# A change to a kernel

A Trainium2 kernel in raw Bass. Each change is traced through the code before it is run; then its result is given, and at the end why.

## The inputs

The reference program's inputs, by name, type and shape:

~~~text
x: float32 [4, 512, 256]
ctx_1024: float32 [4, 512, 256]
g_xattn: float32 [2]
g_ffn: float32 [2]
L0_xattn_wq: float32 [256, 256]
L0_xattn_bq: float32 [256]
L0_xattn_wk: float32 [256, 256]
L0_xattn_bk: float32 [256]
L0_xattn_wv: float32 [256, 256]
L0_xattn_bv: float32 [256]
L0_xattn_wo: float32 [256, 256]
L0_xattn_bo: float32 [256]
L0_xattn_pos_bias: float32 [512, 512]
L0_xattn_gamma: float32 [256]
L0_xattn_beta: float32 [256]
L0_xattn_w1: float32 [256, 1024]
L0_xattn_b1: float32 [1024]
L0_xattn_w2: float32 [1024, 256]
L0_xattn_b2: float32 [256]
L0_ffn_w_router: float32 [8, 256]
L0_ffn_w1_stack: float32 [8, 256, 256]
L0_ffn_w2_stack: float32 [8, 256, 256]
L0_ffn_ws1: float32 [512, 256]
L0_ffn_ws2: float32 [256, 512]
L1_xattn_Wq: float32 [256, 256]
L1_xattn_Wk: float32 [256, 256]
L1_xattn_Wv: float32 [256, 256]
L1_xattn_gru_wih: float32 [768, 256]
L1_xattn_gru_whh: float32 [768, 256]
L1_xattn_gru_bih: float32 [768]
L1_xattn_gru_bhh: float32 [768]
L1_xattn_slot_norm_w: float32 [256]
L1_xattn_input_norm_w: float32 [256]
L1_ffn_router_w: float32 [8, 256]
L1_ffn_gate_w: float32 [8, 256, 512]
L1_ffn_gate_b: float32 [8, 512]
L1_ffn_up_w: float32 [8, 256, 512]
L1_ffn_up_b: float32 [8, 512]
L1_ffn_down_w: float32 [8, 512, 256]
L1_ffn_down_b: float32 [8, 256]
~~~

## The kernel

This version passes the check below. Parts that the changes do not touch are left out, as marked.

~~~python
from contextlib import ExitStack
import numpy as np
import concourse.bass as bass
from concourse import mybir
from concourse.alu_op_type import AluOpType as ALU
P = 128
F32 = mybir.dt.float32
F32R = mybir.dt.float32r
BF16 = mybir.dt.bfloat16
I32 = mybir.dt.int32
U32 = mybir.dt.uint32
ACT = mybir.ActivationFunctionType
AX = mybir.AxisListType.X
B, T, D = 4, 512, 256
TT = T // P
C = D // P
# ... lines 17 to 24 left out
G = 256
CAP = B * T + G
NG = B * T * 2 // G + E
XROWS = E * CAP + 2 * G
ITERS = 3
PAIRS = B // 2
ORDER_A = {
    "pe": "turn0 turn1 qk0 qk1 v0 v1 den0 num0 den1 attn0 num1 attn1 aT0 hid0 aT1 hid1 ffn0 ffn1 "
# ... lines 33 to 56 stand in the diff
COLS = {}
for _name, _n in (("bq", C), ("bk", C), ("bv", C), ("gamma", C), ("beta", C), ("b1", HC), ("w_in", C), ("w_slot", C),
                  ("bih", 3 * C), ("bhh", 3 * C), ("gate_b", E * F2 // P), ("up_b", E * F2 // P)):
    _at = sum(n for _, n in COLS.values())
    COLS[_name] = (_at, _n)
NCOLS = sum(n for _, n in COLS.values())
ROWS = {"bo": 0, "gamma": D, "beta": 2 * D, "b2": 3 * D, "g": 4 * D}
NROWS = 4 * D + 4
def build(nc, x, ctx_in, cols, rows, wq, wk, wv, wo, pos_bias, w1, w2, router1, m1_w1, m1_w2, ws1, ws2,
          Wq, Wk, Wv, wih, whh, router2, gate_w, up_w, down_w, down_b, out):
    top = ExitStack()
    with top:
        def sb(name, shape, dt=F32, where=None):
            return (where or top).enter_context(nc.sbuf_tensor(name, shape, dt))
        sems = {}
        def sem(name):
            if name not in sems:
                sems[name] = top.enter_context(nc.semaphore(name))
            return sems[name]
        x_base = nc.dram_tensor("x_base", (2, B, T, D), F32, kind="Internal").ap()
# ... lines 77 to 97 left out
        dest = [sb(f"dest{m}", [P, B, TT, 2], I32) for m in range(2)]
        share = [sb(f"share{m}", [P, B, TT, 2]) for m in range(2)]
        carry = sb("carry", [P, TT + 1, E])
        expert_of = sb("expert_of", [P, B, TT, 2])
        source = sb("source", [P, B, TT, 2], I32)
        table = [sb(f"table{m}", [1, 64], I32) for m in range(2)]
        tfi = sb("tfi", [P, 2, E], I32)
        two = range(2)
        X = [sb(f"X{h}", [P, TT, D]) for h in two]
        EMB = [sb(f"EMB{h}", [P, TT, D]) for h in two]
        S0 = [sb(f"S0{h}", [P, C, T]) for h in two]
        S1 = [sb(f"S1{h}", [P, TT, D]) for h in two]
        S2 = [sb(f"S2{h}", [P, TT, D]) for h in two]
        HB = [sb(f"HB{h}", [P, HC, T]) for h in two]
        RT = [sb(f"RT{h}", [P, 2, C, T], F32R) for h in two]
        st6 = [sb(f"st6{h}", [P, TT, 6]) for h in two]
# ... lines 114 to 119 stand in the diff
        rbf = [sb(f"rbf{h}", [P, 2, TT, E], BF16) for h in two]
        ONCE = {"act": ("tanh_g", "hbq", "w3_hi", "ew", "gt_hi", "hbg"),
                "dve": ("w3_split", "bb", "g1", "be1", "row_max", "wmax", "ewT", "gt_lo", "gbias"),
                "pe": ("ewT_ps", "gt_ps")}
        def once(ins, name):
            who = next(k for k in ONCE if name in ONCE[k])
            ins.then_inc(sem(f"{who}_once"), 1)
        def after(eng, name):
            who = next(k for k in ONCE if name in ONCE[k])
            eng.wait_ge(sem(f"{who}_once"), ONCE[who].index(name) + 1)
# ... lines 130 to 160 left out
        def moe_buffers(m, f):
# ... lines 162 to 167 left out
            w.split = [sb(f"split{m}{i}", [P, 2, w.cols], F32R, st) for i in two]
# ... lines 169 to 175 left out
        part_m[0].close()
        part_a.close()
        part_c = ExitStack()
        VW = sb("VW", [P, 2, C, D], F32R, part_c)
        GT = sb("GT", [P, 2, C, D], F32R, part_c)
        WIH = sb("WIH", [P, 2, C, 3 * D], F32R, part_c)
        WHH = sb("WHH", [P, 2, C, 3 * D], F32R, part_c)
        KK = [sb(f"KK{h}", [P, 2, C, T], F32R, part_c) for h in two]
# ... lines 184 to 190 stand in the diff
        CN = [sb(f"CN{h}", [P, TT, D], F32, part_c) for h in two]
        raw_wih = HB[0][:, 0:3, :].rearrange("p a b -> p (a b)").rearrange("p (c o) -> p c o", c=C)
        raw_wv = HB[0][:, 3, :].rearrange("p (c o) -> p c o", c=C)
        raw_whh = HB[1][:, 0:3, :].rearrange("p a b -> p (a b)").rearrange("p (c o) -> p c o", c=C)
        raw_q = HB[1][:, 3, :].rearrange("p (c o) -> p c o", c=C)
        raw_k = HB[1][:, 4, :].rearrange("p (c o) -> p c o", c=C)
        rows_h = [HB[h][:, 4:8, :].rearrange("p a b -> p (a b)").rearrange("p (k j d) -> p k j d", k=2, d=D) for h in two]
        def gate_slot(h, d, k):
            if d == 0:
                return HB[h][:, 4 + k]
            return (S1[h][:, 0:2].rearrange("p j d -> p (j d)"), S1[h][:, 2:4].rearrange("p j d -> p (j d)"), S0[h][:, 0], S0[h][:, 1])[k]
        part_c.close()
        moe_buffers(1, F2)
        DB = sb("DB", [P, E, D], F32, part_m[1])
        hbg = sb("hbg", [P, E * F2 // P], F32, part_m[1])
        part_m[1].close()
        pairs = [(pair, 2 * pair + h, h) for pair in range(PAIRS) for h in two]
        of_pair = [[(n, h) for p_, n, h in pairs if p_ == pair] for pair in range(PAIRS)]
        def stages_a(engine):
            for pair in range(PAIRS):
# ... lines 211 to 217 stand in the diff
            def one(item, pair, it):
                stage, h = item[:-1], int(item[-1])
                if stage[0] == "+":
                    stage, it = stage[1:], it + 1
                elif stage[0] == ">":
                    stage, pair, it = stage[1:], pair + 1, 0
                elif stage[0] == "!":
                    stage, it = stage[1:], it if it == ITERS - 1 else ITERS
                elif ":" in stage:
                    when, stage = stage.split(":")
                    pair, it = (pair + 1, 0) if (pair, it) == (0, int(when)) else (PAIRS, 0)
                if pair < PAIRS and it < ITERS:
                    yield stage, 2 * pair + h, h % 2, it, (pair * ITERS + it) * 2 + h
            for item in before.split():
                yield from one(item, 0, 0)
            for pair in range(PAIRS):
                for it in range(ITERS):
                    for item in each.split():
                        yield from one(item, pair, it)
                for item in behind.split():
                    yield from one(item, pair, ITERS - 1)
        def slot_count(n, it):
            return n // 2 * (ITERS + 1) + it + 1
        def split_count(n, it):
            return n // 2 * ITERS + it + 1
# ... lines 243 to 252 stand in the diff
            return slice(at, at + P)
        def down_weights(m, w, f):
            at = w.ups * C * w.fc * P + f * D
            return slice(at, at + D)
        def expert_sources(m, e):
            srcs = (m1_w1, m1_w2) if m == 0 else (gate_w, up_w, down_w)
            at = 0
            for src in srcs:
# ... lines 261 to 264 left out
        def bounds(eng, m, e):
            return (eng.value_load(table[m][0:1, e:e + 1], min_val=0, max_val=NG - 1),
                    eng.value_load(table[m][0:1, E + e:E + e + 1], min_val=1, max_val=NG))
# ... lines 268 to 280 left out
        def attention_weights(sp):
            for h in two:
                sp.wait_ge(sem(f"x_out{h}"), 16 * PAIRS)
            for dst, src in ((raw_wv, Wv), (raw_q, Wq), (raw_k, Wk), (raw_wih, wih), (raw_whh, whh)):
                sp.dma_start(dst, src.rearrange("(c p) o -> p c o", p=P)).then_inc(sem("cw_raw"), 16)
        def group_in(sp, m, t):
            r = sp.value_load(table[m][0:1, bass.ds(t + 2 * E, 1)], min_val=0, max_val=XROWS - G)
            sp.dma_start(moe[m].xg[:], routed[m][bass.ds(r, G), :].rearrange("(a p) d -> p a d", p=P)).then_inc(sem(f"m{m}_xg"), 16)
        def first_group_in(sp, m):
            sp.wait_ge(sem(f"m{m}_table"), 1)
            for e in range(E):
                r = sp.value_load(table[m][0:1, 2 * E + 32 + e:2 * E + 33 + e], min_val=0, max_val=XROWS - G)
# ... lines 293 to 295 left out
            for h in two:
                sp.wait_ge(sem(f"scattered{h}"), 16 * 2 * TT * PAIRS * (m + 1))
# ... lines 298 to 316 left out
        def weights_hi(pool, m, e):
            w = moe[m]
            if e >= 2:
                done = pool.value_load(table[m][0:1, e - 1:e], min_val=1, max_val=NG - 1)
# ... lines 321 to 360 left out
        def moe_dve(dve, m):
# ... lines 362 to 367 left out
            for e in range(E):
                lo, hi = bounds(dve, m, e)
                with dve.Fori(lo, hi) as t:
                    for f in range(w.fc):
                        dve.wait_ge(sem(f"m{m}_act"), t * w.fc + f + 1)
                        a = w.act[:, f % 2]
                        if m == 0:
                            dve.scalar_tensor_tensor(out=w.h[:, f], in0=PS[:, f, 0:G], scalar=0.0, in1=a[:, 0],
                                                     op0=ALU.max, op1=ALU.mult).then_inc(sem(f"m{m}_h"), 1)
                        else:
                            dve.scalar_tensor_tensor(out=a[:, 0], in0=a[:, 0], scalar=1.0, in1=a[:, 1],
                                                     op0=ALU.add, op1=ALU.mult).then_inc(sem(f"m{m}_silu"), 1)
                            dve.wait_ge(sem(f"m{m}_silu"), t * w.fc + f + 1)
                            dve.scalar_tensor_tensor(out=w.h[:, f], in0=PS[:, f, G:2 * G], scalar=col("up_b", e * w.fc + f),
                                                     in1=a[:, 0], op0=ALU.add, op1=ALU.mult).then_inc(sem(f"m{m}_h"), 1)
# ... lines 383 to 434 left out
        def table_dve(dve, m, step, chained):
# ... lines 436 to 459 left out
            step(dve.tensor_tensor(tf[:, 6].rearrange("p (t e) -> p t e", e=E), past, tf[:, 1, 0:E].unsqueeze(1).to_broadcast(shape), ALU.mult))
# ... lines 461 to 464 left out
            step(dve.tensor_scalar(tf[:, 5, 0:32], tf[:, 5, 0:32], float(CAP), None, ALU.mult))
            chained()
            step(dve.scalar_tensor_tensor(out=tf[:, 5, 96:128], in0=tf[:, 5, 64:96], scalar=float(G), in1=tf[:, 5, 0:32], op0=ALU.mult, op1=ALU.add))
            chained()
            step(dve.tensor_copy(table[m][:, 2 * E + 32:3 * E + 32], tf[0:1, 7, 0:E]))
            step(dve.tensor_copy(table[m][:, 0:E], tf[0:1, 3, 0:E]))
            step(dve.tensor_copy(table[m][:, E:2 * E], tf[0:1, 2, 0:E]))
            dve.tensor_copy(table[m][:, 2 * E:2 * E + 32], tf[0:1, 5, 96:128]).then_inc(sem(f"m{m}_table"), 1)
            step(dve.scalar_tensor_tensor(out=tf[:, 0, 0:E], in0=tf[:, 3, 0:E], scalar=float(G), in1=ebase[:], op0=ALU.mult, op1=ALU.subtract))
            which = tf[:, 4].rearrange("p (q e) -> p q e", e=E)
            shape = [P, B * TT * 2, E]
# ... lines 476 to 478 left out
            step(dve.tensor_tensor(which, which, tf[:, 0, 0:E].unsqueeze(1).to_broadcast(shape), ALU.mult))
            chained()
            step(dve.tensor_reduce(tf[:, 1, 0:B * TT * 2], which, AX, ALU.add))
            chained()
            dve.tensor_tensor(source[:].rearrange("p n j k -> p (n j k)"), tf[:, 1, 0:B * TT * 2],
# ... lines 484 to 486 left out
        def _(sp):
            sp.dma_start(rowv[:], rows.partition_broadcast(P)).then_inc(sem("const_in"), 16)
            sp.dma_start(colv[:], cols).then_inc(sem("const_in"), 16)
            def load_next(n):
# ... lines 491 to 493 left out
                sp.dma_start(NC[:], ctx_in[n].rearrange("(j p) d -> p j d", p=P)).then_inc(sem("next_in"), 16)
            def load_residual(n, h):
                if n >= 2:
                    sp.wait_ge(sem(f"x_out{h}"), 16 * (n // 2))
                sp.dma_start(X[h][:], x[n].rearrange("(j p) d -> p j d", p=P)).then_inc(sem(f"x_in{h}"), 16)
# ... lines 499 to 504 left out
            sp.dma_start(S2[0][:].rearrange("p j d -> p (j d)").rearrange("p (c o) -> p c o", c=C), ws1.rearrange("(c p) o -> p c o", p=P)).then_inc(sem("w1_in"), 16)
# ... lines 506 to 511 left out
            for m in two:
# ... lines 513 to 516 left out
                sp.dma_start(outputs.rearrange("(k p q) d -> k p q d", k=3, p=P)[k],
                             zeros[:].unsqueeze(1).to_broadcast([P, NG * G // P // 3, D]))\
                  .then_inc(sem("outputs_filled"), 16)
            for n in two:
                load_residual(n, n)
            raw_in(sp, 0, 0)
            for stage, n, h in stages_a("sp"):
                if stage == "in":
# ... lines 525 to 530 stand in the diff
                    if n + 2 < B:
                        load_residual(n + 2, h)
                    if n == 1:
                        raw_in(sp, 0, 1)
            moe_sp(sp, 0, attention_weights)
            for pair in range(PAIRS):
# ... lines 537 to 543 stand in the diff
                    raw_in(sp, 1, 0)
                for n, h in of_pair[pair]:
                    sp.wait_ge(sem("batch_c"), n + 1)
                    sp.dma_start(x_base[1, n].rearrange("(j p) d -> p j d", p=P), X[h][:]).then_inc(sem(f"x_out{h}"), 16)
            for h in two:
                sp.wait_ge(sem(f"x_out{h}"), 16 * 2 * PAIRS)
            sp.dma_start(DB[:], down_b.rearrange("e d -> (e d)").partition_broadcast(P).rearrange("p (e d) -> p e d", d=D)).then_inc(sem("db_in"), 16)
            first_group_in(sp, 1)
            moe_sp(sp, 1, lambda sp: raw_in(sp, 1, 1))
            for pair in range(PAIRS):
                for n, h in of_pair[pair]:
                    if pair:
                        sp.wait_ge(sem(f"x_out{h}"), 16 * (2 * PAIRS + pair))
                    sp.dma_start(X[h][:], x_base[1, n].rearrange("(j p) d -> p j d", p=P)).then_inc(sem(f"x_in{h}"), 16)
                for n, h in of_pair[pair]:
                    sp.wait_ge(sem("combined"), B + n + 1)
                    sp.dma_start(out[n].rearrange("(j p) d -> p j d", p=P), X[h][:]).then_inc(sem(f"x_out{h}"), 16)
            for h in two:
                sp.wait_ge(sem(f"x_out{h}"), 16 * 3 * PAIRS)
        @block.gpsimd
        def _(pool):
# ... lines 565 to 579 left out
            ln = [0]
            def power(h):
                ln[0] += 1
                pool.wait_ge(sem("var_ready"), ln[0])
                pool.tensor_tensor(rstd[h][:], ve[h][:], minus_half[:], ALU.pow).then_inc(sem("rstd_ready"), 1)
            def scatter(m, n, h):
                pool.wait_ge(sem("dest"), m * B + n + 1)
                for j in range(TT):
                    for kk in range(2):
                        pool.indirect_dma_start(out=routed[m], out_offset=bass.IndirectOffsetOnAxis(ap=dest[m][:, n, j, kk:kk + 1], axis=0),
                                                in_=S2[h][:, j], in_offset=None).then_inc(sem(f"scattered{h}"), 16)
            for h in two:
# ... lines 592 to 601 left out
            raw_ws1 = S2[0][:].rearrange("p j d -> p (j d)").rearrange("p (c o) -> p c o", c=C)
            raw_r = [HB[1][:, 7, m * C * E:(m + 1) * C * E].rearrange("p (c o) -> p c o", c=C) for m in two]
            split = [(raw_r[0], rw[0][:], rw[1][:]), (raw_r[1], rw[2][:], rw[3][:]),
                     (raw_w1, W1[:, 0], W1[:, 1]), (raw_ws1, WS1[:, 0], WS1[:, 1])]
            for raw, hi, lo in split:
                pool.tensor_copy(hi, raw).then_inc(sem("pool_c"), 1)
            for k, (raw, hi, lo) in enumerate(split):
                pool.wait_ge(sem("pool_c"), 13 + k + 1)
                pool.tensor_tensor(lo, raw, hi.bitcast(F32), ALU.subtract).then_inc(sem("w1_split"), 1)
            for stage, n, h in stages_a("pool"):
                if stage == "in":
                    power(h)
# ... lines 614 to 620 stand in the diff
                    if n == 0:
                        after(pool, "be1")
                    pool.tensor_tensor(S1[h][:], S2[h][:], tiles(row("gamma")), ALU.mult).then_inc(sem("atok"), 1)
                    pool.wait_ge(sem("atok"), 2 * n + 1)
                    pool.tensor_tensor(S1[h][:], S1[h][:], tiles(bb[:]), ALU.add).then_inc(sem("atok"), 1)
                    pool.wait_ge(sem(f"x_in{h}"), 16 * (n // 2 + 1))
                    pool.tensor_tensor(X[h][:], X[h][:], tiles(be1[:]), ALU.add).then_inc(sem("xbeta"), 1)
                elif stage == "ffn":
# ... lines 629 to 635 left out
            pool.wait_ge(sem("batch_a"), B)
# ... lines 637 to 645 left out
            def all_stored(m):
                pool.wait_ge(sem("source"), m + 1)
                total = pool.value_load(table[m][0:1, 2 * E - 1:2 * E], min_val=1, max_val=NG)
# ... lines 649 to 653 left out
            for stage, n, h, it, q in stages_c("pool"):
                if stage == "gather":
                    if n == 1:
                        after(pool, "gt_ps")
# ... lines 658 to 660 left out
                elif stage in ("slots", "ctx", "ve"):
# ... lines 662 to 671 left out
                elif stage == "scatter":
                    if n == B - 2:
                        pool.wait_ge(sem("batch_c"), B)
# ... lines 675 to 681 left out
            for pair in range(PAIRS):
                for n, h in of_pair[pair]:
                    if pair:
                        pool.wait_ge(sem("combined"), B + n - 1)
                    gather(1, n, h)
        @block.scalar
        def _(act):
            for m in two:
# ... lines 690 to 697 left out
            def turned_hi(m, n, h):
                act.wait_ge(sem("xnT_ps"), m * B + n + 1)
                act.activation(RT[h][:, 0], banks(h, 2), ACT.Copy).then_inc(sem("xnT_hi"), 1)
            def route_exp(m, n, h):
                act.wait_ge(sem("rt_sub"), m * B + n + 1)
                act.activation(RTM[h][:, 1], RTM[h][:, 0], ACT.Exp).then_inc(sem("rt_exp"), 1)
            for stage, n, h in stages_a("act"):
# ... lines 705 to 707 left out
                elif stage == "qk":
                    if n == 0:
                        after(act, "wmax")
# ... lines 711 to 713 left out
                        after(act, "hbq")
                        after(act, "ewT_ps")
# ... lines 716 to 722 left out
                    for c in range(C):
                        ins = act.activation(S0[h][:, c], bank(h, 2 + c), ACT.Exp, bias=kb[h][:, 1, c:c + 1])
# ... lines 725 to 728 left out
                elif stage == "aT":
                    act.wait_ge(sem("aT_ps"), n + 1)
                    for c in range(C):
                        act.activation(RT[h][:, 0, c], bank(h, 2 + c), ACT.Identity, bias=col("beta", c), scale=col("gamma", c))
                        act.activation(S0[h][:, c], bank(h, 2 + c), ACT.Identity, bias=col("beta", c), scale=col("gamma", c))\
# ... lines 734 to 750 left out
            after(act, "gt_ps")
            once(act.activation(GT[:, 0], PS[:, 7, :].rearrange("p (c o) -> p c o", c=C), ACT.Copy), "gt_hi")
            for stage, n, h, it, q in stages_c("act"):
                if stage == "ctxT":
                    act.wait_ge(sem("inT_ps"), B + n + 1)
                    for c in range(C):
                        act.activation(S0[h][:, c], bank(h, c), ACT.Copy, scale=col("w_in", c))
                        ins = act.activation(RT[h][:, 0, c], bank(h, c), ACT.Copy, scale=col("w_in", c))
                    ins.then_inc(sem("inT_hi"), 1)
                elif stage == "slotT":
                    act.wait_ge(sem("aT_ps"), B + n + 1)
                    act.activation(HT[h][:], banks(h, 2), ACT.Copy).then_inc(sem(f"slot_new{h}"), 1)
                    act.activation(HTS[h][:, 0], banks(h, 2), ACT.Copy).then_inc(sem(f"slot_hi{h}"), 1)
                elif stage == "kk":
                    act.wait_ge(sem("kk_ps"), n + 1)
                    act.wait_ge(sem("inT_lo"), B + n + 1)
                    for c in range(C):
                        act.activation(S0[h][:, c], bank(h, c), ACT.Copy, scale=col("w_slot", c))
                        ins = act.activation(KK[h][:, 0, c], bank(h, c), ACT.Copy, scale=col("w_slot", c))
                    ins.then_inc(sem("kk_hi"), 1)
                elif stage == "v":
                    act.wait_ge(sem("v_ps"), B + n + 1)
                    act.activation(EMB[h][:], token_banks(h, 2), ACT.Copy).then_inc(sem("v_out"), 1)
                elif stage == "sq":
# ... lines 775 to 777 left out
                    act.activation(S0[h][:], HT[h][:], ACT.Square).then_inc(sem("slot_sq"), 1)
                elif stage == "sn":
                    act.wait_ge(sem("sn"), q + 1)
                    act.activation(RT[h][:, 0], S0[h][:], ACT.Copy).then_inc(sem("sn_hi"), 1)
                elif stage in ("expA", "expB"):
                    if q == 0:
                        act.wait_ge(sem("cw_lo"), 3)
                    for j in (0, 1) if stage == "expA" else (2, 3):
                        act.wait_ge(sem("smax"), TT * q + j + 1)
                        act.activation(HB[h][:, j], bank(h, j), ACT.Exp, bias=SM[h][:, 1, j:j + 1], scale=1.0 / 16,
                                       accum_out=SM[h][:, 2, j:j + 1]).then_inc(sem("sexp"), 1)
# ... lines 789 to 818 left out
            after(act, "hbg")
            moe_act(act, 1)
        @block.vector
        def _(dve):
            k = [0]
            def step(ins):
                k[0] += 1
                ins.then_inc(sem("dve_step"), 1)
            def chained():
                dve.wait_ge(sem("dve_step"), k[0])
            ln = [0]
            def normalise(h, src, dst, eps, final):
                for j in range(TT):
                    ins = dve.bn_stats(st6[h][:, j], src[:, j])
                step(ins)
                chained()
                for j in range(TT):
                    ins = dve.bn_aggr(mv[h][:, j], st6[h][:, j])
                step(ins)
                chained()
                dve.tensor_scalar(ve[h][:], mv[h][:, :, 1], eps, None, ALU.add).then_inc(sem("var_ready"), 1)
                ln[0] += 1
                dve.wait_ge(sem("rstd_ready"), ln[0])
                for j in range(TT):
                    ins = dve.tensor_scalar(dst[:, j], src[:, j], mv[h][:, j, 0:1], rstd[h][:, j:j + 1], ALU.subtract, ALU.mult)
# ... lines 844 to 846 left out
            def choose(m, n, h, eps, gate):
                R = RTM[h]
                lg = bank(h, 0)[:, 0:TT * E].rearrange("p (j e) -> p j e", e=E)
                q = m * B + n
# ... lines 851 to 859 left out
                step(dve.tensor_tensor(R[:, 1], R[:, 1], R[:, 7, :, 2:3].to_broadcast([P, TT, E]), ALU.mult))
# ... lines 861 to 887 left out
                step(dve.tensor_scalar(R[:, 7, :, 6], R[:, 7, :, 5], tanh_g[:, gate:gate + 1], None, ALU.mult))
                chained()
                step(dve.tensor_tensor(share[m][:, n], R[:, 2, :, 0:2], R[:, 7, :, 6:7].to_broadcast([P, TT, 2]), ALU.mult))
                dve.wait_ge(sem("chosen"), q + 1)
                step(dve.tensor_copy(carry[:, 0], carry[:, TT]))
            def place(m, n, h):
                R = RTM[h]
                q = m * B + n
# ... lines 896 to 899 left out
                for kk in range(2):
                    step(dve.tensor_tensor(R[:, 4 + kk], R[:, 4 + kk], R[:, 0], ALU.mult))
# ... lines 902 to 905 left out
            def turned_lo(m, n, h):
                dve.wait_ge(sem("xnT_hi"), m * B + n + 1)
                lo_part(h, banks(h, 2), "xnT_lo")
            def embed(n, h):
# ... lines 910 to 913 left out
                normalise(h, NX, S1[h], 1e-5, step)
                chained()
                dve.tensor_tensor(EMB[h][:], S1[h][:], NC[:], ALU.add).then_inc(sem("emb"), 1)
            dve.wait_ge(sem("pool_c"), 11)
            for h in two:
                embed(h, h)
            after(dve, "w3_hi")
            once(dve.tensor_tensor(W3[:, 1].rearrange("p w c o -> p w (c o)"), HB[1][:, 0:3, :],
                                   W3[:, 0].rearrange("p w c o -> p w (c o)").bitcast(F32), ALU.subtract), "w3_split")
            after(dve, "tanh_g")
# ... lines 924 to 929 stand in the diff
                elif stage == "turn":
                    dve.wait_ge(sem("inT_hi"), n + 1)
                    lo_part(h, banks(h, 0), "inT_lo")
                elif stage == "qk":
                    if n == 0:
                        dve.wait_ge(sem("pool_c"), 13)
                        once(dve.tensor_reduce(wmax[:], HB[0][:, 0:TT, :], AX, ALU.max), "row_max")
                        after(dve, "row_max")
                        once(dve.tensor_scalar(wmax[:], wmax[:], -1.0, None, ALU.mult), "wmax")
                        after(dve, "ewT_ps")
# ... lines 940 to 947 left out
                    step(dve.tensor_scalar(HB[h][:, 6:8], HB[h][:, 6:8], 0.5, 0.5, ALU.mult, ALU.add))
                elif stage == "v":
                    dve.wait_ge(sem("v_ps"), n + 1)
                    dve.wait_ge(sem("ek"), n + 1)
                    dve.tensor_tensor(HB[h][:, 2:4], HB[h][:, 0:2], banks(h, 0), ALU.mult).then_inc(sem("ekv"), 1)
                elif stage == "den":
                    dve.wait_ge(sem("den_ps"), n + 1)
                    step(dve.reciprocal(S0[h][:], banks(h, 2)))
                elif stage == "num":
                    dve.wait_ge(sem("num_ps"), n + 1)
                    chained()
                    step(dve.tensor_tensor(S0[h][:], banks(h, 0), S0[h][:], ALU.mult))
                    chained()
                    for c in range(C):
                        ins = dve.scalar_tensor_tensor(out=HB[h][:, 4 + c], in0=S0[h][:, c], scalar=col("bv", c),
                                                       in1=HB[h][:, 6 + c], op0=ALU.add, op1=ALU.mult)
                    ins.then_inc(sem("yT"), 1)
                elif stage == "attn":
                    dve.wait_ge(sem("attn_ps"), n + 1)
                    dve.wait_ge(sem("embo"), n + 1)
                    step(dve.tensor_tensor(S1[h][:], token_banks(h, 0), EMB[h][:], ALU.add))
# ... lines 969 to 971 left out
                    else:
                        dve.wait_ge(sem(f"scattered{h}"), 16 * 2 * TT * (n // 2))
                    normalise(h, S1[h], S2[h], 1e-5, lambda ins: ins.then_inc(sem("r_norm"), 1))
                elif stage == "aT":
                    for c in range(C):
                        dve.wait_ge(sem("aT"), C * n + c + 1)
                        dve.tensor_tensor(RT[h][:, 1, c], S0[h][:, c], RT[h][:, 0, c].bitcast(F32), ALU.subtract).then_inc(sem("aT_lo"), 1)
# ... lines 979 to 982 left out
                elif stage == "ffn":
                    dve.wait_ge(sem("ffn_ps"), n + 1)
                    dve.wait_ge(sem("atok"), 2 * n + 2)
                    step(dve.tensor_tensor(S2[h][:], token_banks(h, 0), S1[h][:], ALU.add))
                    chained()
                    normalise(h, S2[h], S1[h], 1e-5, step)
                    chained()
                    dve.wait_ge(sem("xbeta"), n + 1)
                    step(dve.tensor_tensor(S1[h][:], S1[h][:], tiles(g1[:]), ALU.mult))
                    chained()
                    step(dve.tensor_tensor(X[h][:], X[h][:], S1[h][:], ALU.add))
                    chained()
                    normalise(h, X[h], S2[h], 1e-5, lambda ins: ins.then_inc(sem("xn"), 1))
                elif stage == "xnT":
                    turned_lo(0, n, h)
                elif stage == "logits":
                    choose(0, n, h, 0.0, 2)
                elif stage == "rank":
# ... lines 1001 to 1006 stand in the diff
                                             scalar=tanh_g[:, 2:3],
                                             in1=X[h][:].rearrange("p j d -> p (j d)"), op0=ALU.mult, op1=ALU.add)\
                       .then_inc(sem("batch_a"), 1)
            dve.wait_ge(sem("m0_table"), 1)
            moe_dve(dve, 0)
            def combine(m, n, h):
                x_t = residual(n, h) if m == 0 else X[h]
# ... lines 1014 to 1020 stand in the diff
                        ins = dve.scalar_tensor_tensor(out=x_t[:, j], in0=rows_h[h][:, kk, j], scalar=share[m][:, n, j, kk:kk + 1],
                                                       in1=x_t[:, j], op0=ALU.mult, op1=ALU.add)
                        if kk == 1 and j == TT - 1:
                            ins.then_inc(sem("combined"), 1)
                        elif j == TT - 1:
                            step(ins)
                            chained()
            after(dve, "gt_hi")
            once(dve.tensor_tensor(GT[:, 1], PS[:, 7, :].rearrange("p (c o) -> p c o", c=C), GT[:, 0].bitcast(F32), ALU.subtract), "gt_lo")
            step(dve.tensor_tensor(gbias[:, 0:4], col("bih", 0, 4), col("bhh", 0, 4), ALU.add))
            chained()
            step(dve.tensor_scalar(gbias[:, 0:4], gbias[:, 0:4], 0.5, None, ALU.mult))
            once(dve.tensor_scalar(gbias[:, 4:6], col("bhh", 4, 2), 0.5, None, ALU.mult), "gbias")
            for stage, n, h, it, q in stages_c("dve"):
                if stage == "combine":
# ... lines 1036 to 1065 stand in the diff
                elif stage == "slotT":
                    dve.wait_ge(sem(f"slot_hi{h}"), split_count(n, 0))
                    dve.tensor_tensor(HTS[h][:, 1], banks(h, 2), HTS[h][:, 0].bitcast(F32), ALU.subtract).then_inc(sem(f"slot_lo{h}"), 1)
                elif stage == "kk":
                    dve.wait_ge(sem("kk_hi"), n + 1)
                    dve.tensor_tensor(KK[h][:, 1], S0[h][:], KK[h][:, 0].bitcast(F32), ALU.subtract).then_inc(sem("kk_lo"), 1)
                elif stage == "ve":
                    dve.wait_ge(sem("ss_ps"), q + 1)
                    dve.tensor_scalar(ve[h][:], bank(h, 0)[:, 0:TT], 1.0 / D, 1e-6, ALU.mult, ALU.add).then_inc(sem("var_ready"), 1)
                    ln[0] += 1
                    dve.wait_ge(sem("rstd_ready"), ln[0])
                    for j in range(TT):
                        ins = dve.tensor_scalar(S1[h][:].rearrange("p j d -> p (j d)")[:, j * P:(j + 1) * P], ident[:], rstd[h][:, j:j + 1], None, ALU.mult)
                    ins.then_inc(sem("diag"), 1)
                elif stage == "sn":
                    dve.wait_ge(sem("rsb_ps"), q + 1)
                    dve.tensor_tensor(S0[h][:], HT[h][:], bank(h, 1).unsqueeze(1).to_broadcast([P, C, T]), ALU.mult).then_inc(sem("sn"), 1)
                elif stage == "snlo":
                    dve.wait_ge(sem("sn_hi"), q + 1)
                    dve.tensor_tensor(RT[h][:, 1], S0[h][:], RT[h][:, 0].bitcast(F32), ALU.subtract).then_inc(sem("sn_lo"), 1)
                elif stage in ("maxA", "maxB"):
                    for j in (0, 1) if stage == "maxA" else (2, 3):
                        dve.wait_ge(sem("score_ps"), TT * q + j + 1)
                        step(dve.tensor_reduce(SM[h][:, 0, j:j + 1], bank(h, j), AX, ALU.max))
                        chained()
                        dve.tensor_scalar(SM[h][:, 1, j:j + 1], SM[h][:, 0, j:j + 1], -1.0 / 16, None, ALU.mult).then_inc(sem("smax"), 1)
                elif stage == "vp":
                    dve.wait_ge(sem("sexp"), TT * (q + 1))
                    if it == 0:
                        dve.wait_ge(sem("v_out"), n + 1)
                    step(dve.reciprocal(SM[h][:, 3], SM[h][:, 2]))
                    chained()
                    dve.tensor_copy(VP[h][:, :, D:D + 1], SM[h][:, 3].unsqueeze(2))
                    for j in range(TT):
                        ins = dve.tensor_scalar(VP[h][:, j, 0:D], EMB[h][:, j], SM[h][:, 3, j:j + 1], None, ALU.mult)
                    ins.then_inc(sem("vp"), 1)
                elif stage == "upd":
                    dve.wait_ge(sem("upd_ps"), q + 1)
                    if n >= 2 and it == 0:
                        dve.wait_ge(sem(f"scattered{h}"), 16 * 2 * TT * (PAIRS + 1))
                    step(dve.tensor_scalar(SM[h][:, 0], banks(h, 0, TT)[:, :, D], 1e-6, None, ALU.add))
                    chained()
                    step(dve.reciprocal(SM[h][:, 4], SM[h][:, 0]))
                    chained()
                    for j in range(TT):
                        ins = dve.tensor_scalar(S2[h][:, j], bank(h, j)[:, 0:D], SM[h][:, 4, j:j + 1], None, ALU.mult)
# ... lines 1112 to 1115 left out
                elif stage in ("ga", "gb"):
                    d = "ab".index(stage[1])
                    dve.wait_ge(sem("r_out"), C * q + d + 1)
                    step(dve.scalar_tensor_tensor(out=gate_slot(h, d, 3), in0=gate_slot(h, d, 0), scalar=1.0, in1=gate_slot(h, d, 1), op0=ALU.add, op1=ALU.mult))
# ... lines 1120 to 1122 left out
                elif stage in ("za", "zb"):
# ... lines 1124 to 1126 left out
                    step(dve.scalar_tensor_tensor(out=gate_slot(h, d, 1), in0=gate_slot(h, d, 2), scalar=1.0, in1=gate_slot(h, d, 0), op0=ALU.add, op1=ALU.mult))
                    chained()
                    ins = dve.scalar_tensor_tensor(out=HT[h][:, d], in0=gate_slot(h, d, 1), scalar=0.5, in1=gate_slot(h, d, 3), op0=ALU.mult, op1=ALU.add)
                    if stage == "zb":
                        ins.then_inc(sem(f"slot_new{h}"), 1)
                elif stage == "lo":
                    dve.wait_ge(sem(f"slot_hi{h}"), split_count(n, it))
                    dve.tensor_tensor(HTS[h][:, 1], HT[h][:], HTS[h][:, 0].bitcast(F32), ALU.subtract).then_inc(sem(f"slot_lo{h}"), 1)
                elif stage == "final":
                    dve.wait_ge(sem("final_ps"), n + 1)
                    if n >= 2:
                        dve.wait_ge(sem(f"x_out{h}"), 16 * (PAIRS + 1))
                    step(dve.scalar_tensor_tensor(out=X[h][:].rearrange("p j d -> p (j d)"), in0=banks(h, 0).rearrange("p b t -> p (b t)"),
                                                  scalar=tanh_g[:, 1:2], in1=residual(n, h)[:].rearrange("p j d -> p (j d)"), op0=ALU.mult, op1=ALU.add))
                    chained()
                    normalise(h, X[h], S2[h], 1e-5, lambda ins: ins.then_inc(sem("batch_c"), 1))
# ... lines 1143 to 1152 left out
            for pair in range(PAIRS):
                for n, h in of_pair[pair]:
                    combine(1, n, h)
        @block.tensor
        def _(pe):
# ... lines 1158 to 1162 left out
            def parts(t, *at):
                return tuple(t[(slice(None), i) + at] for i in two)
            def turn_xn(m, n, h, ready):
                pe.wait_ge(sem(ready), n + 1)
                turn(h, 2, S2[h], "xnT_ps")
            def logits(m, n, h):
                pe.wait_ge(sem("xnT_lo"), m * B + n + 1)
# ... lines 1170 to 1174 left out
            def ranks(m, n, h):
                pe.wait_ge(sem("chosen"), m * B + n + 1)
# ... lines 1177 to 1180 left out
            for stage, n, h in stages_a("pe"):
# ... lines 1182 to 1186 left out
                elif stage == "qk":
                    if n == 0:
                        after(pe, "w3_split")
                    if n == 1:
                        after(pe, "ewT")
# ... lines 1192 to 1200 left out
                    if n == 0:
                        after(pe, "ew")
# ... lines 1203 to 1207 left out
                elif stage == "v":
# ... lines 1209 to 1215 left out
                    for j in range(TT):
                        for c in range(C):
                            ins = pe.transpose(token_banks(h, 2)[:, j, c * P:(c + 1) * P], S0[h][:, c, j * P:(j + 1) * P], ident[:])
                    ins.then_inc(sem("ek_ps"), 1)
                elif stage in ("den", "num"):
                    pe.wait_ge(sem("ek" if stage == "den" else "ekv"), n + 1)
                    if n == 0:
                        after(pe, "ewT")
# ... lines 1224 to 1229 left out
                elif stage == "attn":
# ... lines 1231 to 1237 left out
                elif stage == "aT":
                    pe.wait_ge(sem("r_norm"), n + 1)
                    turn(h, 2, S2[h], "aT_ps")
                elif stage == "hid":
                    pe.wait_ge(sem("aT_lo"), C * (n + 1))
# ... lines 1243 to 1268 left out
                elif stage == "table":
# ... lines 1270 to 1274 left out
                            ins = pe.matmul(token_banks(h, 2)[:, j], HB[h][:, f, j * P:(j + 1) * P], WS2[:, f], start=f == 0, stop=f == SC - 1)
                    ins.then_inc(sem("shared_ps"), 1)
            pe.wait_ge(sem("m0_table"), 1)
            moe_pe(pe, 0)
            pe.wait_ge(sem("cw_raw"), 80)
            for c in range(C):
                for o in range(C):
                    ins = pe.matmul(PS[:, 7, c * D:(c + 1) * D], raw_k[:, o, c * P:(c + 1) * P], raw_q[:, o], start=o == 0, stop=o == C - 1)
# ... lines 1283 to 1291 stand in the diff
                elif stage == "ctxT":
                    if n >= 2:
                        pe.wait_ge(sem("dest"), B + n - 1)
                    pe.wait_ge(sem("pn"), n + 1)
                    turn(h, 0, context_in(n, h)[1], "inT_ps")
                elif stage == "kk":
                    after(pe, "gt_lo")
                    pe.wait_ge(sem("inT_lo"), B + n + 1)
                    for c in range(C):
                        for c2 in range(C):
                            ins = product(pe, bank(h, c), parts(GT, c2, slice(c * P, (c + 1) * P)), parts(RT[h], c2), c2 == 0, c2 == C - 1)
# ... lines 1303 to 1309 stand in the diff
                    ins.then_inc(sem("v_ps"), 1)
                elif stage == "ss":
                    pe.wait_ge(sem("slot_sq"), q + 1)
                    for j in range(TT):
                        for c in range(C):
                            ins = pe.matmul(bank(h, 0)[:, j:j + 1], S0[h][:, c, j * P:(j + 1) * P], ones[:, 0:1], start=c == 0, stop=c == C - 1)
                    ins.then_inc(sem("ss_ps"), 1)
                elif stage == "rsb":
                    pe.wait_ge(sem("diag"), q + 1)
                    pe.matmul(bank(h, 1), ones[:], S1[h][:].rearrange("p j d -> p (j d)")[:, 0:T], start=True, stop=True).then_inc(sem("rsb_ps"), 1)
                elif stage in ("scoreA", "scoreB"):
                    pe.wait_ge(sem("sn_lo"), q + 1)
                    if it == 0:
                        pe.wait_ge(sem("v_out"), n + 1)
# ... lines 1324 to 1333 left out
                elif stage == "uT":
                    pe.wait_ge(sem("upd"), q + 1)
                    turn(h, 0, S2[h], "uT_ps")
                elif stage in ("ha", "hb", "ra", "rb", "na", "nb", "za", "zb"):
                    d = "ab".index(stage[1])
                    if stage == "ha":
                        if q == 0:
                            pe.wait_ge(sem("cw_lo"), 3)
                            after(pe, "gbias")
                        pe.wait_ge(sem("uT_lo"), q + 1)
                        pe.wait_ge(sem(f"slot_lo{h}"), split_count(n, it))
# ... lines 1345 to 1370 left out
def lay_out(inputs):
# ... lines 1372 to 1380 left out
    return {
        "x": a["x"], "ctx_in": a["ctx_1024"],
# ... lines 1383 to 1393 left out
def program(nc, arrays):
    aps = {name: nc.dram_tensor(name, v.shape, mybir.dt.from_np(v.dtype), kind="ExternalInput").ap()
           for name, v in arrays.items()}
    build(nc, out=nc.dram_tensor("out", (B, T, D), F32, kind="ExternalOutput").ap(), **aps)
# ... lines 1398 to 1405 left out
~~~

## The check

Each version is built for the chip and then run in the instruction-level simulator with its race detector on. The run must end, and the outputs must be finite and agree with the reference within bounds. A version can fail by a data race, a semaphore race, a deadlock, NaN or inf, wrong values, a read of memory that it has not written, or a refusal by the build. The simulator fills memory that was never written with NaN and refuses most reads of bytes that still belong to an earlier tile.

## Change 1, to the kernel above

~~~diff
--- before.py
+++ after.py
@@ -33,24 +33,24 @@
           "xnT0 logits0 up0 xnT1 logits1 rank0 up1 rank1 table1 down0 down1",
     "act": "turn0 turn1 qk0 qk1 v0 v1 aT0 hid0 aT1 hid1 xnT0 up0 xnT1 logits0 logits1 up1",
     "dve": "turn0 turn1 qk0 qk1 v0 v1 den0 num0 den1 attn0 num1 aT0 attn1 hid0 aT1 hid1 ffn0 xnT0 ffn1 "
-           "xnT1 logits0 rank0 logits1 rank1 in0 table1 down0 in1 down1",
-    "pool": "turn0 turn1 attn0 attn1 aT0 aT1 ffn0 ffn1 in0 down0 in1 down1",
+           "xnT1 logits0 rank0 logits1 rank1 in0 table1 ctx0 down0 in1 ctx1 down1",
+    "pool": "turn0 turn1 attn0 attn1 aT0 aT1 ffn0 ffn1 in0 down0 in1 down1 ctx0 ctx1",
     "sp": "in0 in1 down0 down1",
 }
 ORDER_C = {
-    "pe": ("slotT0 ctxT0 slotT1 ctxT1 kk0 v0 kk1 v1 ss0 rsb0",
-           "scoreA0 scoreB0 ss1 rsb1 upd0 scoreA1 uT0 scoreB1 ha0 ra0 na0 za0 upd1 hb0 rb0 uT1 nb0 zb0 "
+    "pe": ("ctxT0 ctxT1 kk0 v0 kk1 v1 slotT0 slotT1 ss0 rsb0",
+           "scoreA0 ss1 scoreB0 rsb1 upd0 scoreA1 uT0 scoreB1 ha0 ra0 na0 za0 upd1 hb0 rb0 uT1 nb0 zb0 "
            "ha1 ra1 na1 +ss0 za1 !final0 hb1 +rsb0 rb1 nb1 zb1 !xnT0",
            "logits0 final1 rank0 xnT1 >slotT0 logits1 >ctxT0 rank1 >kk0 >slotT1 >v0 >ctxT1 >kk1 >ss0 >v1 >rsb0"),
-    "act": ("ctxT0 slotT0 ctxT1 slotT1 kk0 v0 sq0 kk1 v1 sq1 sn0",
+    "act": ("ctxT0 ctxT1 kk0 v0 kk1 v1 slotT0 sq0 slotT1 sq1 sn0",
             "expA0 expB0 sn1 expA1 uT0 expB1 ha0 ra0 na0 za0 hb0 rb0 uT1 nb0 zb0 "
             "ha1 +sq0 ra1 na1 za1 hb1 +sn0 rb1 nb1 zb1 +sq1 +hi0 +hi1 !xnT0",
             "exp0 xnT1 >slotT0 exp1 >ctxT0 >kk0 >slotT1 >v0 >sq0 >ctxT1 >kk1 >v1 >sq1 >sn0"),
-    "dve": ("combine0 slots0 ctx0 combine1 slots1 ctx1 ctxT0 slotT0 ctxT1 slotT1 kk0 ve0 kk1 sn0 snlo0",
-            "maxA0 maxB0 ve1 vp0 sn1 snlo1 upd0 maxA1 uT0 maxB1 0:combine0 0:combine1 vp1 1:ctx0 2:ctx1 "
+    "dve": ("ctxT0 ctxT1 kk0 kk1 combine0 slots0 slotT0 combine1 slots1 ve0 slotT1 sn0 snlo0",
+            "maxA0 ve1 maxB0 vp0 sn1 snlo1 upd0 maxA1 uT0 maxB1 0:combine0 0:combine1 vp1 1:ctx0 2:ctx1 "
             "ga0 za0 1:slots0 2:slots1 upd1 gb0 uT1 zb0 ga1 +ve0 za1 !final0 +sn0 +snlo0 gb1 zb1 +lo0 +lo1 !xnT0",
             "final1 choose0 place0 xnT1 >slotT0 choose1 place1 >ctxT0 >kk0 >slotT1 >ctxT1 >ve0 >kk1 >sn0 >snlo0"),
-    "pool": ("gather0 gather1 slots0 ctx0 slots1 ctx1 weights0 >gather0 >gather1 ve0",
+    "pool": ("gather0 gather1 slots0 slots1 ve0 weights0 >gather0 >gather1",
              "ve1 1:ctx0 2:ctx1 ha0 1:slots0 2:slots1 hb0 +ve0 ha1 !final0 hb1",
              "final1 scatter0 scatter1 >ve0"),
 }
@@ -114,6 +114,7 @@
         mv = [sb(f"mv{h}", [P, TT, 2]) for h in two]
         ve = [sb(f"ve{h}", [P, TT]) for h in two]
         rstd = [sb(f"rstd{h}", [P, TT]) for h in two]
+        SM = [sb(f"SM{h}", [P, 5, TT]) for h in two]
         kb = [sb(f"kb{h}", [P, 2, C]) for h in two]
         RTM = [sb(f"RTM{h}", [P, 8, TT, E]) for h in two]
         rix = [sb(f"rix{h}", [P, TT, E], U32) for h in two]
@@ -184,7 +185,6 @@
         HT = [sb(f"HT{h}", [P, C, T], F32, part_c) for h in two]
         HTS = [sb(f"HTS{h}", [P, 2, C, T], F32R, part_c) for h in two]
         VP = [sb(f"VP{h}", [P, TT, D + 4], F32, part_c) for h in two]
-        SM = [sb(f"SM{h}", [P, 5, TT], F32, part_c) for h in two]
         gbias = sb("gbias", [P, 3 * C], F32, part_c)
         XN = [sb(f"XN{h}", [P, TT, D], F32, part_c) for h in two]
         SN = [sb(f"SN{h}", [P, TT, D], F32, part_c) for h in two]
@@ -211,7 +211,7 @@
                 for item in ORDER_A[engine].split():
                     stage, h = item[:-1], int(item[-1])
                     n = 2 * (pair + (stage == "in")) + h
-                    if n < B and (stage != "table" or n == B - 1):
+                    if n < B and (stage not in ("table", "ctx") or pair == PAIRS - 1):
                         yield stage, n, h
         def stages_c(engine):
             before, each, behind = ORDER_C[engine]
@@ -243,10 +243,10 @@
         def residual(n, h):
             return X[h] if n < 2 else XN[h]
         def slots_in(n, h):
-            return S1[h] if n < 2 else SN[h]
+            return S2[h] if n < 2 else SN[h]
         def context_in(n, h):
             if n < 2:
-                return S0[h][:].rearrange("p c t -> p (c t)").rearrange("p (j d) -> p j d", d=D), S2[h]
+                return S0[h][:].rearrange("p c t -> p (c t)").rearrange("p (j d) -> p j d", d=D), S1[h]
             return CN[h][:], CN[h]
         def up_weights(m, w, u, c, f):
             at = (u * C + c) * w.fc * P + f * P
@@ -525,6 +525,9 @@
                     load_next(n)
                 elif stage == "down":
                     if n == PAIRS * 2 - 2:
+                        for k in two:
+                            sp.wait_ge(sem("aT_lo"), C * (n + k + 1))
+                            sp.dma_start(context_in(k, k)[0], ctx_in[k].rearrange("(j p) d -> p j d", p=P)).then_inc(sem("context_in"), 16)
                         first_group_in(sp, 0)
                     sp.wait_ge(sem("batch_a"), n + 1)
                     sp.dma_start(x_base[0, n].rearrange("(j p) d -> p j d", p=P), X[h][:]).then_inc(sem(f"x_out{h}"), 16)
@@ -537,7 +540,8 @@
                 for n, h in of_pair[pair]:
                     loaded = sem(f"x_in{h}" if pair == 0 else f"second_in{h}")
                     sp.dma_start(residual(n, h)[:], x_base[0, n].rearrange("(j p) d -> p j d", p=P)).then_inc(loaded, 16)
-                    sp.dma_start(context_in(n, h)[0], ctx_in[n].rearrange("(j p) d -> p j d", p=P)).then_inc(loaded, 16)
+                    if pair:
+                        sp.dma_start(context_in(n, h)[0], ctx_in[n].rearrange("(j p) d -> p j d", p=P)).then_inc(loaded, 16)
             for pair in range(PAIRS):
                 if pair == PAIRS - 1:
                     sp.wait_ge(sem("batch_c"), B)
@@ -614,7 +618,7 @@
                 elif stage == "turn":
                     pool.wait_ge(sem("inT_ps"), n + 1)
                     pool.tensor_tensor(EMB[h][:], EMB[h][:], tiles(row("bo")), ALU.add).then_inc(sem("embo"), 1)
-                elif stage == "attn":
+                elif stage in ("attn", "ctx"):
                     power(h)
                 elif stage == "aT":
                     pool.wait_ge(sem("r_norm"), n + 1)
@@ -924,6 +928,26 @@
             once(dve.tensor_tensor(bb[:], row("beta"), row("b2"), ALU.add), "bb")
             once(dve.tensor_scalar(g1[:], row("gamma"), tanh_g[:, 0:1], None, ALU.mult), "g1")
             once(dve.tensor_scalar(be1[:], row("beta"), tanh_g[:, 0:1], None, ALU.mult), "be1")
+            def context(n, h):
+                ctx_t, to = context_in(n, h)
+                dve.wait_ge(sem("context_in") if n < 2 else sem(f"second_in{h}"), 32)
+                for j in range(TT):
+                    ins = dve.bn_stats(st6[h][:, j], ctx_t[:, j])
+                step(ins)
+                chained()
+                for j in range(TT):
+                    ins = dve.bn_aggr(mv[h][:, j], st6[h][:, j])
+                step(ins)
+                chained()
+                step(dve.tensor_tensor(SM[h][:, 0], mv[h][:, :, 0], mv[h][:, :, 0], ALU.mult))
+                chained()
+                dve.scalar_tensor_tensor(out=ve[h][:], in0=mv[h][:, :, 1], scalar=1e-6, in1=SM[h][:, 0], op0=ALU.add, op1=ALU.add)\
+                   .then_inc(sem("var_ready"), 1)
+                ln[0] += 1
+                dve.wait_ge(sem("rstd_ready"), ln[0])
+                for j in range(TT):
+                    ins = dve.tensor_scalar(to[:, j], ctx_t[:, j], rstd[h][:, j:j + 1], None, ALU.mult)
+                ins.then_inc(sem("pn"), 1)
             for stage, n, h in stages_a("dve"):
                 if stage == "in":
                     embed(n, h)
@@ -1001,6 +1025,8 @@
                     place(0, n, h)
                 elif stage == "table":
                     table_dve(dve, 0, step, chained)
+                elif stage == "ctx":
+                    context(h, h)
                 elif stage == "down":
                     dve.wait_ge(sem("shared_ps"), n + 1)
                     dve.scalar_tensor_tensor(out=X[h][:].rearrange("p j d -> p (j d)"), in0=banks(h, 2).rearrange("p b t -> p (b t)"),
@@ -1014,7 +1040,7 @@
                 if m == 0 and n >= 2:
                     dve.wait_ge(sem(f"second_in{h}"), 32)
                 else:
-                    dve.wait_ge(sem(f"x_in{h}"), 16 * PAIRS + 32 + (m and 16 * (n // 2 + 1)))
+                    dve.wait_ge(sem(f"x_in{h}"), 16 * (PAIRS + 1) + (m and 16 * (n // 2 + 1)))
                 dve.wait_ge(sem(f"rows{h}"), 16 * 2 * TT * (m * PAIRS + n // 2 + 1))
                 for kk in range(2):
                     for j in range(TT):
@@ -1036,30 +1062,11 @@
                     combine(0, n, h)
                 elif stage == "slots":
                     dve.wait_ge(sem("combined"), n + 1)
+                    if n < 2:
+                        dve.wait_ge(sem(f"scattered{h}"), 16 * 2 * TT * PAIRS)
                     normalise(h, residual(n, h), slots_in(n, h), 1e-5, lambda ins: ins.then_inc(sem("slot0"), 1))
                 elif stage == "ctx":
-                    ctx_t, to = context_in(n, h)
-                    if n < 2:
-                        dve.wait_ge(sem("slot0"), n + 1)
-                    else:
-                        dve.wait_ge(sem(f"second_in{h}"), 32)
-                    for j in range(TT):
-                        ins = dve.bn_stats(st6[h][:, j], ctx_t[:, j])
-                    step(ins)
-                    chained()
-                    for j in range(TT):
-                        ins = dve.bn_aggr(mv[h][:, j], st6[h][:, j])
-                    step(ins)
-                    chained()
-                    step(dve.tensor_tensor(SM[h][:, 0], mv[h][:, :, 0], mv[h][:, :, 0], ALU.mult))
-                    chained()
-                    dve.scalar_tensor_tensor(out=ve[h][:], in0=mv[h][:, :, 1], scalar=1e-6, in1=SM[h][:, 0], op0=ALU.add, op1=ALU.add)\
-                       .then_inc(sem("var_ready"), 1)
-                    ln[0] += 1
-                    dve.wait_ge(sem("rstd_ready"), ln[0])
-                    for j in range(TT):
-                        ins = dve.tensor_scalar(to[:, j], ctx_t[:, j], rstd[h][:, j:j + 1], None, ALU.mult)
-                    ins.then_inc(sem("pn"), 1)
+                    context(n, h)
                 elif stage == "ctxT":
                     dve.wait_ge(sem("inT_hi"), B + n + 1)
                     dve.tensor_tensor(RT[h][:, 1], S0[h][:], RT[h][:, 0].bitcast(F32), ALU.subtract).then_inc(sem("inT_lo"), 1)
@@ -1283,9 +1290,9 @@
             once(ins, "gt_ps")
             for stage, n, h, it, q in stages_c("pe"):
                 if stage == "slotT":
-                    if n == 1:
-                        after(pe, "gt_lo")
-                    if n >= 2:
+                    if n < 2:
+                        pe.wait_ge(sem("v_out"), n + 1)
+                    else:
                         pe.wait_ge(sem("xnT_lo"), B + n - 1)
                     pe.wait_ge(sem("slot0"), n + 1)
                     turn(h, 2, slots_in(n, h), "aT_ps")
@@ -1303,7 +1310,8 @@
                     ins.then_inc(sem("kk_ps"), 1)
                 elif stage == "v":
                     pe.wait_ge(sem("cw_lo"), 1)
-                    pe.wait_ge(sem(f"slot_lo{h}"), split_count(n, 0))
+                    if n >= 2:
+                        pe.wait_ge(sem(f"slot_lo{h}"), split_count(n, 0))
                     for j in range(TT):
                         for c in range(C):
                             ins = product(pe, token_banks(h, 2)[:, j], parts(RT[h], c, slice(j * P, (j + 1) * P)), parts(VW, c), c == 0, c == C - 1)
~~~

### Trace

1. The diff, hunk by hunk.
- ORDER_A: dve gains `ctx0`, `ctx1`; pool gains `ctx0 ctx1` at its end.
- ORDER_C: in their first parts pe and act run ctxT, kk and v before slotT, and dve runs ctxT and kk before it. dve drops ctx from its first part. pe interleaves `scoreA0 ss1 scoreB0 rsb1`, dve `maxA0 ve1 maxB0`. pool moves `weights0` behind `ve0`.
- SM moves from part_c to top.
- stages_a: ctx is yielded only for the last pair.
- slots_in becomes S2 and the context output S1 for n < 2; the context input stays S0.
- SP: two loads on a new semaphore `context_in`, waiting on `aT_lo`; the later context load is limited to pair 1.
- pool: ctx runs `power(h)`.
- dve: `context` is factored out; the combine wait constant changes; slots waits on `scattered{h}`.
- pe: slotT waits `v_out` for n < 2; v waits `slot_lo` only for n >= 2.

2. SM bytes. [P,5,4] fp32 is 80 B, 160 B for both halves. `context` now runs in phase A, before part_c is live, and SM at top has its own bytes there. Growth is tiny, so no sum is needed. SM[h][:,0] is written by `tensor_tensor` before it is read, with `chained()` between.

3. S0 load. In pair 1, SP reaches n=2 and waits `aT_lo` >= 2*3 = 6, then 2*4 = 8. The dve reads S0[h] in aT, incrementing per c, so 6 covers n=2 (h=0) and 8 covers n=3 (h=1). The ACT write of S0 in aT precedes that dve read. Could PE still read S0? Its printed phase-A read is the transpose in v, which precedes den, num, attn and aT. Both DMAs add 16 to one semaphore. The wait is for the full 32, so it does not mistake partial counts for one DMA. Both halves wait for both loads.

4. Deadlock around ctx. SP needs only `aT_lo` for these loads and issues them before `first_group_in`. dve has passed aT long before ctx0, and table1 precedes ctx0, so `m0_table` is also met. Might SP be stuck earlier, in `raw_in(sp, 0, 1)` at n == 1? If its waits needed the pool past `batch_a` there would be a cycle. Those lines are left out; nothing printed shows such a wait.

5. The pool's power order. dve pair 1 ends `table1 ctx0 down0 ctx1 down1`; pool ends `down0 down1 ctx0 ctx1`. `in` is skipped, as n would be 4 or 5. The dve's var_ready increments after ffn come from ctx0 then ctx1, and pool answers power(0), power(1). Pool down lines are left out. `scatter` waits `dest`, which is tied to placement at rank, before ctx. With that wait there is no cycle.

6. S1 as context output. In phase A, S1's last use is `X += S1` on dve in ffn, followed by `chained()`. The down stage reads banks and X. Pool's atok writes precede ffn's wait for 2n+2. The new write is ordered. `pn` becomes 1 and 2, and pe ctxT waits n+1, so S1 is ready. The dve diag write to S1 in ve follows the ss and slotT chain and dve's earlier ctxT, so PE has finished reading.

7. S2 as slots. The scatter DMAs read S2. Per h there are 8 DMAs of 16 per pair, 128; two pairs make 256. The new wait is 16*2*4*2 = 256, the full total. The later `upd` write of S2 comes after `upd_ps`, behind slotT on PE. Closed by the scattered wait.

8. x_in counts. Phase A gives 32 per h and the residual reload 16, total 48. The combine wait is 16*3 = 48. For m=1 it is 48+16 = 64, then 80, matching one load per pair. `second_in{h}` still receives two loads, 32.

9. Banks. Half h owns 4h..4h+3. ctxT and kk use the first two, v and slotT the last two. v1 writes 6 and 7; bank 7 holds GT, but kk0 precedes it with `after(pe, "gt_lo")`. slotT(n) waits `v_out` n+1, so ACT's read of v is done. ACT and dve then both read banks 2,3 of slotT, dve after `slot_hi`. That increment follows both ACT reads, so the two do not collide. scoreB reuses those banks after `sn_lo`; dve runs slotT before sn, and sq/sn come after ACT's HT copy.

10. Does ctxT write PSUM that the expert phase still reads? Formerly `pn` followed combine. Now it is met early, so ctxT0 (banks 0,1) and ctxT1 (4,5) lean only on PE program order and `cw_raw`. Up results in bank f are consumed before `m0_h`, presumably awaited by the down matmuls. The bank of the down output and any closing wait of moe_pe are left out. The printed passing line already overwrites bank 7 directly after moe_pe, but it says nothing about banks 4,5. This stays open.

11. KK is in part_c and is now written without waiting for the gathers. Does it overlay expert buffers still being stored? part_m[0] closes before part_a, so part_c begins where part_a began. KK starts 4096+4096+12288+12288 = 32768 B above that. part_a's size is left out; no overlap is shown.

12. `weights0` after `ve0`. PE v0 needs `cw_lo` >= 1. ACT kk1 comes after v0, and dve combine0 comes after kk1. Pool slots0 waits for dve slots0. If `cw_lo` 1 came only from pool `weights0`, the cycle would close. The `cw_lo` increments are left out. The waits of 1 at v and 3 at expA/ha show VW is split first and WIH, WHH separately awaited, which fits VW being split ahead of the gathers. For counts 2 and 3, pool ve0 needs dve ve0, ss0, slotT0 and v0, none of which needs 3. The new place therefore works if only the GRU parts are there.

13. Remaining orders. dve `maxA0 ve1 maxB0`: ve1 needs ss1, which PE issues after scoreA0 and which waits for ACT sq1 in the preceding part. rsb1 waits diag 2 from ve1. scoreB0 has no need of ve1. ACT expB0 needs maxB0, which arrives. The pool answers ve1 first in each trip. var_ready in phase C starts slots0, slots1, ve0 on both engines. ctx for n = 2, 3 keeps `1:ctx0` and `2:ctx1` before their slots on both. dve ctxT0 needs inT_hi from ACT, which follows gt_hi; no cycle. The pe v wait dropped for n < 2 guarded slotT's banks, and slotT now comes later.

14. Weighing. Every printed count and order agrees. The riskiest new access is the early load into S0, closed by `sp.wait_ge(sem("aT_lo"), C * (n + k + 1))`. The open places are ctxT's PSUM write after moe_pe and the source of `cw_lo` 1; neither has a printed line that makes it fail. The forecast is a pass with moderate confidence. A PSUM race at ctxT1 or a hang on `cw_lo` are the likeliest alternatives.

Verdict before the run: it passes the check (chance of passing: 62 in 100).

### Result

The version passed the check.

## Why change 1 passed

A near version read memory that it had not written, or went out of bounds:

~~~text
RuntimeError: Attempt to read data for sbuf tensor split01 (id: 78) accessed memory that's potentially conflicting with
  - SM0 (line 70, 
~~~

From that version to this one:

~~~diff
--- before.py
+++ after.py
@@ -115,4 +115,5 @@
         ve = [sb(f"ve{h}", [P, TT]) for h in two]
         rstd = [sb(f"rstd{h}", [P, TT]) for h in two]
+        SM = [sb(f"SM{h}", [P, 5, TT]) for h in two]
         kb = [sb(f"kb{h}", [P, 2, C]) for h in two]
         RTM = [sb(f"RTM{h}", [P, 8, TT, E]) for h in two]
@@ -185,5 +186,4 @@
         HTS = [sb(f"HTS{h}", [P, 2, C, T], F32R, part_c) for h in two]
         VP = [sb(f"VP{h}", [P, TT, D + 4], F32, part_c) for h in two]
-        SM = [sb(f"SM{h}", [P, 5, TT], F32, part_c) for h in two]
         gbias = sb("gbias", [P, 3 * C], F32, part_c)
         XN = [sb(f"XN{h}", [P, TT, D], F32, part_c) for h in two]
~~~

The change moves the context normalisation of sequences 0 and 1 to the end of phase A, through `context(h, h)` under ORDER_A's `ctx0` and `ctx1`. That code writes scratch: `step(dve.tensor_tensor(SM[h][:, 0], ...))`. In the kernel before the change, `SM` belonged to `part_c`. That region is allocated after `part_m[0].close()` and `part_a.close()`, so its bytes may coincide with buffers of the first expert phase.

The near version kept `SM` there. Its message reports a read of `split01` in memory potentially conflicting with `SM0`. By name, `split01` is buffer 1 of `w.split` for m = 0. Likely the early write to `SM[0]` fell on split weights that a later read still needed; the message names the two tensors but not the two instructions.

The line that prevents this is `SM = [sb(f"SM{h}", [P, 5, TT]) for h in two]` at top level. It gives 80 B per half and partition that no phase shares. The rule comes from the code's nested stacks and the simulator's message: a scratch tensor may be written only while its bytes are its own.

The other early buffers are also top-level. `S0` is loaded only after `aT_lo` reaches 6 and 8. `S1` is rewritten after dve's last printed use in ffn. `S2` waits for 256 on `scattered{h}`.

On a chip. No chip run of this version is shown, and a pass in the simulator leaves that open.

The trace in hindsight. The forecast was right. Step 2 decided it: `context` now runs in phase A and `SM` at top has its own bytes. It did not say which tensor the old place would hit, and step 14 ranked the S0 load as the riskiest access instead.



Step 10 (expert output banks), step 11 (size of part_a) and step 12 (who increments `cw_lo` first) rested on left-out lines, as did step 5's use of the pool's down stage. The pass shows that the check met no race or hang there. Step 11's doubt about overlays was well aimed: the near run shows that `SM0`, then in part_c, lay over an expert buffer. It does not show this for `KK`.

To carry over. When a stage moves into an earlier phase, list every tensor it writes, small scratch included, and check that none lies on bytes which that earlier phase still uses.
